# A change to a kernel

A Trainium2 kernel in raw Bass. Each change is traced through the code before it is run; then its result is given, and at the end why.

## The inputs

From the reference program:

~~~python
kernel_name = 'mk_gnn_resnorm_d2_gnn_r8_fb1a2a'
~~~

The reference program's inputs, by name, type and shape:

~~~text
x: float32 [12500, 128]
src: int32 [400000]
dst: int32 [400000]
edge_attr_64: float32 [400000, 64]
L0_gnn_W: float32 [128, 128]
L0_gnn_b: float32 [128]
L1_gnn_W: float32 [128, 128]
L1_gnn_att_src: float32 [128]
L1_gnn_att_dst: float32 [128]
L1_gnn_bias: float32 [128]
L1_gnn_We: float32 [64, 128]
L1_gnn_be: float32 [128]
~~~

## The kernel

This version passes the check below. Parts that the changes do not touch are left out, as marked.

~~~python
from contextlib import ExitStack
import concourse.bass as bass
from concourse import mybir
F32 = mybir.dt.float32
BF16 = mybir.dt.bfloat16
I32 = mybir.dt.int32
ALU = mybir.AluOpType
ACT = mybir.ActivationFunctionType
AX_X = mybir.AxisListType.X
P = 128
CHUNKS = 2
GE = CHUNKS * P
U = 8
# ... lines 14 to 16 left out
SLOPE = 0.2
# ... lines 18 to 24 left out
def after(eng, sem, count):
    if isinstance(count, int) and count <= 0:
        return
    eng.wait_ge(sem, count)
# ... lines 29 to 40 left out
def live(i, u, unroll, lag, total):
    return not isinstance(i, int) or 0 <= unroll * i + u - lag < total
def build(nc, x, src, dst, w0, b0, w1, att_src, att_dst, bias, out):
    N, D = x.shape
    E = src.shape[0]
    ET = E // P
    ETP = cdiv(ET, HT * HB) * HT * HB
    NB = cdiv(N, P)
    STEPS = cdiv(NB + 1, STEP)
    NC = STEPS * STEP
    NP = NC * P
    G = E // GE + NB
    G = cdiv(G, U) * U
# ... lines 54 to 62 left out
    def step_rows(t, s):
        return t[bass.ds(s * (STEP * P), STEP * P), :].rearrange("(q p) f -> p q f", p=P)
    def block_of(eng, g):
        return eng.value_load(group_block[0:1, BO + g:BO + g + 1], min_val=0, max_val=NB)
    def blocks_from(eng, engine, g, n):
        return nc.values_load_multi_w_load_instructions(
            group_block[0:1, bass.ds(BO + g, n)], engines=[engine], min_val=0, max_val=NB,
            skip_runtime_bounds_check_because="they are counts of at most NB ones")[1]
    with ExitStack() as ctx:
        def sb(name, shape, dt=F32, to=ctx):
            return to.enter_context(nc.sbuf_tensor(name, shape, dt))
        def psum(name, shape, dt=F32, to=ctx):
            return to.enter_context(nc.psum_tensor(name, shape, dt))
        def sem(name):
            return ctx.enter_context(nc.semaphore(name))
# ... lines 78 to 84 left out
        before = sb("before", [P, P])
# ... lines 86 to 90 left out
        group_block = sb("group_block", [1, BO + G], I32)
        group_edge = sb("group_edge", [1, G], I32)
        node3 = sb("node3", [P, NC, 3])
# ... lines 94 to 106 left out
        with ExitStack() as ph:
# ... lines 108 to 121 left out
            with nc.Block() as block:
# ... lines 123 to 153 left out
                def _(dve):
# ... lines 155 to 166 left out
                    nc.vector.tensor_scalar(before[:, :], earlier[:, :], TINY, 1.0, ALU.mult, ALU.add).then_inc(s_const, 1)
# ... lines 168 to 176 left out
                    dve.wait_ge(s_const, 12)
                    dve.wait_ge(s_split, 2)
                    def onehot(i, u):
                        b = HB * i + u
                        after(dve, s_counted, b - HB + 1)
                        for k, at, n in ((0, 0, P), (1, P, NB)):
                            last = nc.vector.tensor_tensor(
                                onehots[:, u, at:at + n, :], iota_rep[:, 0:n, :],
                                lohi[:, k, None, bass.ds(b * HT, HT)].broadcast_to([P, n, HT]), ALU.is_equal)
                        last.then_inc(s_onehot, 1)
                    ticks(dve, BATCHES, HB, 0, onehot)
                    high = ~(P - 1)
                    dve.wait_ge(s_load[1], 16)
                    nc.vector.tensor_scalar(bits[:, 1, :], dst_i[:, :], high, None, ALU.bitwise_and).then_inc(s_bits, 1)
                    nc.vector.tensor_scalar(bits[:, 2, :], src_i[:, :], high, None, ALU.bitwise_and).then_inc(s_bits, 1)
                    dve.wait_ge(s_bits, 4)
                    nc.vector.tensor_copy(parts[:, 0, :, 1], bits[:, 1, :]).then_inc(s_cast, 1)
                    nc.vector.tensor_copy(parts[:, 1, :, 1], bits[:, 0, :]).then_inc(s_cast, 1)
                    nc.vector.tensor_copy(parts[:, 0, :, 0], bits[:, 2, :]).then_inc(s_cast, 1)
                    dve.wait_ge(s_cast, 3)
                    nc.vector.tensor_scalar(bits[:, 0, :], src_i[:, :], P - 1, None, ALU.bitwise_and).then_inc(s_bits, 1)
                    dve.wait_ge(s_bits, 5)
                    nc.vector.tensor_copy(parts[:, 1, :, 0], bits[:, 0, :]).then_inc(s_cast, 1)
                    nc.vector.memset(pad_parts[:, 0, :, 0], float(N // P * P)).then_inc(s_cast, 1)
                    nc.vector.memset(pad_parts[:, 1, :, 0], float(N % P)).then_inc(s_cast, 1)
                    nc.vector.memset(pad_parts[:, 0, :, 1], float(2 * NP)).then_inc(s_cast, 1)
                    nc.vector.memset(pad_parts[:, 1, :, 1], 0.0).then_inc(s_cast, 1)
                    dve.wait_ge(s_counted, BATCHES)
                    nc.vector.tensor_copy(hist[:, 0:NB], ps_hist[:, :]).then_inc(s_hist, 1)
                @block.tensor
                def _(pe):
                    def count(i, u):
                        b = HB * i + u
                        pe.wait_ge(s_onehot, b + 1)
                        for j in range(HT):
                            last = nc.tensor.matmul(
                                ps_hist[:, :], onehots[:, u, 0:P, j], onehots[:, u, P:P + NB, j],
                                start=isinstance(i, int) and i == 0 and u == 0 and j == 0,
                                stop=isinstance(i, int) and b == BATCHES - 1 and j == HT - 1,
                                skip_group_check=True)
                        last.then_inc(s_counted, 1)
                    for t in range(HB):
                        count(0, t)
                    with pe.Fori(1, BATCHES // HB - 1) as i:
                        for u in range(HB):
                            count(i, u)
                    for u in range(HB):
                        count(BATCHES // HB - 1, u)
        s_w = sems("s_w_", 4)
        s_x = sems("s_x_", 2)
        s_xpad = sem("s_xpad")
        s_xt = sem("s_xt")
        s_xtc = sem("s_xtc")
        s_xw = sem("s_xw")
        s_xb = sem("s_xb")
        s_y = sem("s_y")
        s_deg = sem("s_deg")
        s_sqrt = sem("s_sqrt")
        s_dis = sem("s_dis")
        s_cnt = sem("s_cnt")
        s_ng = sem("s_ng")
        s_incl = sem("s_incl")
        s_past = sem("s_past")
        s_tab = sem("s_tab")
        s_tabc = sem("s_tabc")
# ... lines 242 to 248 stand in the diff
        with ExitStack() as ph:
            w0_sb = sb("w0_sb", [P, D], F32, ph)
            b0_bc = sb("b0_bc", [P, D], F32, ph)
            xs = sb("xs", [P, 2, STEP, D], F32, ph)
            xT = sb("xT", [P, 2, STEP * P], F32, ph)
            xb = sb("xb", [P, 2, STEP, D], F32, ph)
            root = sb("root", [P, NC], F32, ph)
            gi = sb("gi", [P, G], I32, ph)
            gf = sb("gf", [P, G], F32, ph)
            past = sb("past", [P, G], F32, ph)
            edge_base = sb("edge_base", [1, G], F32, ph)
            ng_i = sb("ng_i", [P, 2], I32, ph)
            ng = sb("ng", [P, 4], F32, ph)
            ps_xt = [psum(f"ps_xt{k}", [P, STEP * P], F32, ph) for k in range(2)]
            ps_xw = [psum(f"ps_xw{k}", [P, STEP, D], F32, ph) for k in range(2)]
            ps_cnt = psum("ps_cnt", [P, 2], F32, ph)
            ps_tab = psum("ps_tab", [P, GW], F32, ph)
            with nc.Block() as block:
                @block.gpsimd
                def _(pool):
                    nc.gpsimd.iota(gi[:, :], [[1, G]], base=0, channel_multiplier=0).then_inc(s_giota, 1)
                @block.sync
                def _(sp):
                    sp.dma_start(w0_sb[:, :], w0).then_inc(s_w[0], 16)
                    sp.dma_start(b0_bc[:, :], b0.rearrange("(o f) -> o f", o=1).broadcast_to([P, D])
                                 ).then_inc(s_w[1], 16)
                    def load(i, u):
                        s = 2 * i + u
                        after(sp, s_xt, s - 1)
                        if isinstance(i, int) and s == STEPS - 1:
                            sp.wait_ge(s_xpad, 1)
                            q = TAIL // P
                            if q:
                                sp.dma_start(xs[:, u, 0:q, :], x[N - TAIL:N - TAIL + q * P, :].rearrange(
                                    "(q p) f -> p q f", p=P)).then_inc(s_x[u], 16)
                            sp.dma_start(xs[0:TAIL - q * P, u, q, :], x[N - TAIL + q * P:N, :]).then_inc(s_x[u], 16)
                        else:
                            sp.dma_start(xs[:, u, :, :], step_rows(x, s)).then_inc(s_x[u], 16)
                    ticks(sp, STEPS, 2, 0, load)
                @block.tensor
                def _(pe):
                    pe.matmul(ps_cnt[0:NB, 0:1], hist[:, 0:NB], ones[:, 0:1], start=True, stop=True).then_inc(s_cnt, 1)
                    pe.wait_ge(s_ng, 3)
                    pe.matmul(ps_cnt[0:NB, 1:2], upto[0:NB, 0:NB], ng[0:NB, 1:2], start=True,
                              stop=True).then_inc(s_incl, 1)
                    pe.wait_ge(s_past, 1)
                    for c in range(GPARTS):
                        w = min(GW, G - c * GW)
                        for r, col in enumerate((ones[0:NB, 0:1], ng[0:NB, 2:3])):
                            after(pe, s_tabc, 2 * c + r)
                            pe.matmul(ps_tab[0:1, 0:w], col, past[0:NB, c * GW:c * GW + w], start=True,
                                      stop=True).then_inc(s_tab, 1)
                    def step(i, u):
                        s = 2 * i + u
                        if live(i, u, 2, 0, STEPS):
                            last = isinstance(i, int) and s == STEPS - 1
                            pe.wait_ge(s_x[u], 16 * (i + 1) + (16 if last and TAIL // P else 0))
                            after(pe, s_xtc, s - 1)
                            for q in range(STEP):
                                t = pe.transpose(ps_xt[u][:, q * P:(q + 1) * P], xs[:, u, q, :], ident[:, :])
                            t.then_inc(s_xt, 1)
                        if live(i, u, 2, 1, STEPS):
                            v = 1 - u
                            pe.wait_ge(s_xtc, s)
                            after(pe, s_xb, s - 2)
                            if isinstance(i, int) and s == 1:
# ... lines 315 to 321 left out
                def _(act):
                    act.wait_ge(s_deg, 1)
                    nc.scalar.activation(root[:, :], dis[:, :], ACT.Sqrt).then_inc(s_sqrt, 1)
                    def copy(i, u):
                        s = 2 * i + u
                        act.wait_ge(s_xt, s + 1)
                        after(act, s_xw, s - 1)
# ... lines 329 to 331 left out
                def _(dve):
# ... lines 333 to 343 left out
                    nc.vector.scalar_tensor_tensor(out=ng[0:NB, 2:3], in0=ng[0:NB, 1:2], scalar=-float(GE),
                                                   in1=ng[0:NB, 0:1], op0=ALU.mult, op1=ALU.add).then_inc(s_ng, 1)
# ... lines 346 to 353 left out
                    nc.vector.tensor_scalar(edge_base[0:1, :], gf[0:1, :], float(GE), None,
                                            ALU.mult).then_inc(s_past, 1)
                    dve.wait_ge(s_past, 2)
                    for c in range(GPARTS):
                        w = min(GW, G - c * GW)
# ... lines 359 to 371 left out
                    def scale(i, u):
# ... lines 373 to 377 left out
                        nc.vector.tensor_tensor(
                            y[:, bass.ds(s * (STEP * P), STEP * P)].rearrange("p (q f) -> p q f", f=D), xb[:, u, :, :],
                            dis[:, bass.ds(s * STEP, STEP)].unsqueeze(2).broadcast_to([P, STEP, D]),
                            ALU.mult).then_inc(s_y, 1)
# ... lines 382 to 404 left out
        s_msgc = sem("s_msgc")
        s_saved = sem("s_saved")
        s_scat = [sems(f"s_scat{v}_", CHUNKS) for v in range(4)]
        def copy_of(u, j):
            return (CHUNKS * u + j) % COPIES
        with ExitStack() as ph:
            rows = sb("rows", [2, U, GE, 2], BF16, ph)
            ones_bf = sb("ones_bf", [2, P], BF16, ph)
            cols = sb("cols", [P, U, 2 * CHUNKS], F32, ph)
            oh = sb("oh", [P, 2, CHUNKS, P], BF16, ph)
            same = sb("same", [P, 2, CHUNKS, P], BF16, ph)
            dup = sb("dup", [P, 2, CHUNKS], F32, ph)
            dup_i = sb("dup_i", [P, 2, CHUNKS], I32, ph)
            later = sb("later", [P, 2, CHUNKS], F32, ph)
            idx = sb("idx", [P, 4, CHUNKS], I32, ph)
            mix = sb("mix", [P, 2, CHUNKS * P], F32, ph)
            msg = sb("msg", [P, 4, CHUNKS, D], F32, ph)
            ps_bc = [psum(f"ps_bc{k}", [P, 512], F32, ph) for k in range(2)]
            ps_mix = [psum(f"ps_mix{k}", [P, CHUNKS * P], F32, ph) for k in range(2)]
            ps_msg = [psum(f"ps_msg{k}", [P, CHUNKS, D], F32, ph) for k in range(2)]
            with nc.Block() as block:
                @block.sync
                def _(sp):
                    def load(i, u):
                        g = U * i + u
                        first = sp.value_load(group_edge[0:1, bass.ds(g, 1)], min_val=0, max_val=E)
                        after(sp, s_bc, g - U + 1)
                        sp.dma_start(rows[:, u, :, :].rearrange("o e c -> o (e c)"),
                                     edges[:, bass.ds(first, GE), :].rearrange("o e c -> o (e c)")
                                     ).then_inc(s_row[u], 16)
                    ticks(sp, G, U, 0, load)
                @block.tensor
                def _(pe):
                    pe.wait_ge(s_ones, 1)
                    LB = 2
                    def tick(i, u, blocks=None):
                        t = U * i + u
                        if live(i, u, U, 0, G):
                            ps = ps_bc[u % 2]
                            after(pe, s_oh, t - 1)
                            pe.wait_ge(s_row[u], 16 * (i + 1))
                            for c in range(2):
                                for j in range(CHUNKS):
                                    k = GE + CHUNKS * c + j
                                    pe.matmul(ps[:, k:k + 1], rows[:, u, j * P:(j + 1) * P, c], ones_bf[:, 0:1],
                                              start=True, stop=True)
                            pe.matmul(ps[:, 0:GE], ones_bf[:, :], rows[:, u, :, 0], start=True,
                                      stop=True).then_inc(s_bc, 1)
                        if live(i, u, U, 1, G):
                            v = (u - 1) % 2
                            after(pe, s_mixc, t - 2)
                            pe.wait_ge(s_oh, t)
                            for j in range(CHUNKS):
                                m = pe.matmul(ps_mix[v][:, j * P:(j + 1) * P], oh[:, v, j, :], same[:, v, j, :],
                                              start=True, stop=True)
                            m.then_inc(s_mix, 1)
                        if live(i, u, U, LB, G):
                            v = u % 2
                            b = blocks[u] if blocks else block_of(pe, t - LB)
                            after(pe, s_msgc, t - 3)
                            pe.wait_ge(s_mixc, t - 1)
                            for j in range(CHUNKS):
                                m = pe.matmul(ps_msg[v][:, j, :], mix[:, v, j * P:(j + 1) * P],
                                              y[:, bass.ds(b * P, P)], start=True, stop=True)
                            m.then_inc(s_msg, 1)
# ... lines 470 to 476 stand in the diff
                        here, last = live(i, u, U, 0, G), live(i, u, U, 1, G)
                        v, w = u % 2, (u - 1) % 2
                        ps = ps_bc[v]
                        def matches(j):
                            nc.vector.scalar_tensor_tensor(
                                out=same[:, v, j, :], in0=ps[:, j * P:(j + 1) * P], scalar=cols[:, u, j:j + 1],
                                in1=before[:, :], op0=ALU.is_equal, op1=ALU.mult, accum_out=dup[:, v, j:j + 1])
                            return nc.vector.tensor_scalar(oh[:, v, j, :], iota_bf[:, :],
                                                           cols[:, u, CHUNKS + j:CHUNKS + j + 1], None, ALU.is_equal)
                        if here:
                            b = blocks[BO + u] if blocks else block_of(dve, t)
                            if u % 4 == 0:
                                after(dve, s_saved, 2 * i + u // 4 - 1)
                            dve.wait_ge(s_bc, t + 1)
                            nc.vector.tensor_copy(cols[:, u, 0:CHUNKS], ps[:, GE:GE + CHUNKS])
                            nc.vector.tensor_scalar(cols[:, u, CHUNKS:2 * CHUNKS], ps[:, GE + CHUNKS:GE + 2 * CHUNKS],
                                                    block_base[:, bass.ds(b, 1)], None, ALU.subtract).then_inc(s_cols, 1)
                        if last:
                            dve.wait_ge(s_oh, t)
                            nc.vector.tensor_copy(dup_i[:, w, :], dup[:, w, :]).then_inc(s_whole, 1)
                        if here:
                            after(dve, s_mix, t - 1)
                            dve.wait_ge(s_cols, t + 1)
                            matches(0)
                        if last:
                            dve.wait_ge(s_whole, t)
                            nc.vector.tensor_tensor(later[:, w, :], dup[:, w, :], dup_i[:, w, :],
                                                    ALU.not_equal).then_inc(s_later, 1)
                        if here:
                            for _ in range(1, CHUNKS):
                                m = matches(_)
                            m.then_inc(s_oh, 1)
                        if last:
                            v4 = (u - 1) % 4
                            for j in range(CHUNKS):
                                after(dve, s_scat[v4][j], 16 * uses(i, u, 5, 4))
                            dve.wait_ge(s_later, t)
                            nc.vector.scalar_tensor_tensor(out=idx[:, v4, :], in0=later[:, w, :], scalar=trash[:, 0:1],
                                                           in1=cols[:, (u - 1) % U, 0:CHUNKS], op0=ALU.mult,
                                                           op1=ALU.max).then_inc(s_idx, 1)
                    ticks(dve, G, U, 1, tick, lambda i: blocks_from(dve, mybir.EngineType.DVE, U * i - BO, U + BO))
                @block.scalar
                def _(act):
                    def tick(i, u):
                        t = U * i + u
                        if live(i, u, U, 0, G):
                            v = u % 2
                            after(act, s_msg, t - 1)
                            act.wait_ge(s_mix, t + 1)
                            nc.scalar.copy(mix[:, v, :], ps_mix[v][:, :]).then_inc(s_mixc, 1)
                            if u % 4 == 3:
                                act.wait_ge(s_cols, t + 1)
                                act.nop(nofuse=True)
                                nc.scalar.copy(edge_tab[:, bass.ds(4 * (t - 3), 16)],
                                               cols[:, u - 3:u + 1, :].rearrange("p s c -> p (s c)")
                                               ).then_inc(s_saved, 1)
                        if live(i, u, U, 1, G):
                            v, v4 = (u - 1) % 2, (u - 1) % 4
                            for j in range(CHUNKS):
                                after(act, s_scat[v4][j], 16 * uses(i, u, 5, 4))
                            act.wait_ge(s_msg, t)
                            nc.scalar.copy(msg[:, v4, :, :], ps_msg[v][:, :, :]).then_inc(s_msgc, 1)
                    ticks(act, G, U, 1, tick)
                @block.gpsimd
                def _(pool):
                    def tick(i, u):
# ... lines 543 to 545 left out
                        for j in range(CHUNKS):
                            after(pool, s_scat[(u - 2) % 4][j], 16 * uses(i, u, 2, 4))
                            pool.nop(nofuse=True)
                            pool.indirect_dma_start(
                                sums[copy_of(u, j)], bass.IndirectOffsetOnAxis(idx[:, u % 4, j:j + 1], 0),
                                msg[:, u % 4, j, :], None, compute_op=ALU.add).then_inc(s_scat[u % 4][j], 16)
                    ticks(pool, G, U, 0, tick)
                    for v in range(4):
                        for j in range(CHUNKS):
                            pool.wait_ge(s_scat[v][j], 16 * (G // 4))
# ... lines 556 to 576 left out
        with ExitStack() as ph:
# ... lines 578 to 594 left out
            with nc.Block() as block:
                @block.sync
                def _(sp):
# ... lines 598 to 600 left out
                    def load(i, u):
                        s = 2 * i + u
                        after(sp, s_res, 3 * (s - 1))
                        if isinstance(i, int) and s == STEPS - 1:
# ... lines 605 to 620 left out
                def _(act):
                    act.wait_ge(s_wt, 1)
                    nc.scalar.copy(w1t[:, :], ps_t[0][:, 0:D]).then_inc(s_wtc, 1)
                    def step(i, u):
# ... lines 625 to 628 left out
                        if live(i, u, 2, 1, STEPS):
                            v = 1 - u
                            act.wait_ge(s_x1t, s)
                            after(act, s_h, s - 2)
                            nc.scalar.copy(x1T[:, v, :], ps_t[v][:, :]).then_inc(s_x1tc, 1)
                            act.wait_ge(s_h, s)
                            if not isinstance(i, int) or s - 1 >= 2:
                                act.wait_ge(s_out1[v], 32 * (i if u else i - 1) if not isinstance(i, int)
                                            else 32 * ((s - 1) // 2))
                                after(act, s_hx1, s - 2)
# ... lines 639 to 647 left out
                def _(pe):
# ... lines 649 to 655 left out
                    def step(i, u):
                        s = 2 * i + u
                        if live(i, u, 2, 0, STEPS):
                            pe.wait_ge(s_x1n, STEP * (s + 1))
                            after(pe, s_x1tc, s - 1)
# ... lines 661 to 663 left out
                        if live(i, u, 2, 1, STEPS):
                            v = 1 - u
                            pe.wait_ge(s_x1tc, s)
                            after(pe, s_hxc, s - 2)
                            after(pe, s_node, 3 * (s - 2))
# ... lines 669 to 674 left out
                def _(dve):
# ... lines 676 to 679 left out
                    nc.vector.tensor_scalar(wcat[:, D:D + 2], ps_h[0][:, 0, 0:2], -1.0, None, ALU.mult).then_inc(s_wcat, 1)
                    def nodes(v, s):
                        dve.wait_ge(s_hxc, s + 1)
                        nc.vector.tensor_copy(node3[:, bass.ds(s * STEP, STEP), 2], hxs[:, v, :, D]).then_inc(s_node, 1)
                        nc.vector.tensor_copy(node3[:, bass.ds(s * STEP, STEP), 0], hxs[:, v, :, D + 1]).then_inc(s_node, 1)
                        dve.wait_ge(s_node, 3 * s + 2)
                        nc.vector.memset(hxs[:, v, :, D], 1.0).then_inc(s_hx1, 1)
                        dve.wait_ge(s_hx1, s + 1)
                        nc.vector.tensor_copy(
                            acc[:, bass.ds(s * (STEP * (P + 1)), STEP * (P + 1))].rearrange("p (q f) -> p q f", f=P + 1),
                            hxs[:, v, :, 0:D + 1]).then_inc(s_node, 1)
                    def step(i, u):
                        s = 2 * i + u
                        if live(i, u, 2, 0, STEPS):
                            tail = isinstance(i, int) and s == STEPS - 1
                            n = 1 + COPIES
                            dve.wait_ge(s_in[u], 16 * n * (i + 1) + (16 if tail and TAIL // P else 0))
                            r0, r1 = (res[:, u, k, :, :].rearrange("p q f -> p (q f)") for k in range(2))
                            r0q, r1q = (res[:, u, k, :, :] for k in range(2))
                            nc.vector.tensor_tensor(r0, cs[:, u, 0, :], cs[:, u, 1, :], ALU.add).then_inc(s_sum, 1)
                            nc.vector.tensor_tensor(r1, cs[:, u, 2, :], cs[:, u, 3, :], ALU.add).then_inc(s_sum, 1)
                            dve.wait_ge(s_sum, 3 * s + 2)
                            nc.vector.tensor_tensor(r0, r0, r1, ALU.add).then_inc(s_sum, 1)
                            dve.wait_ge(s_sum, 3 * s + 3)
                            nc.vector.tensor_tensor(r1, r0, y[:, bass.ds(s * (STEP * P), STEP * P)],
                                                    ALU.add).then_inc(s_res, 1)
                            dve.wait_ge(s_res, 3 * s + 1)
                            nc.vector.tensor_tensor(r0q, r1q, dis[:, bass.ds(s * STEP, STEP)].unsqueeze(2).broadcast_to(
                                [P, STEP, D]), ALU.mult).then_inc(s_res, 1)
                            dve.wait_ge(s_res, 3 * s + 2)
                            nc.vector.tensor_tensor(r1, r0, xs[:, u, :], ALU.add).then_inc(s_res, 1)
                            dve.wait_ge(s_res, 3 * s + 3)
                            for q in range(STEP):
                                nc.vector.bn_stats(stats[:, u, q, :], r1q[:, q, :]).then_inc(s_st, 1)
                            dve.wait_ge(s_st, STEP * (s + 1))
                            after(dve, s_ri, s - 1)
                            dve.nop(nofuse=True)
                            for q in range(STEP):
                                nc.vector.bn_aggr(mv[:, u, q, :], stats[:, u, q, :]).then_inc(s_ag, 1)
                            dve.wait_ge(s_rt, s + 1)
                            nc.vector.reciprocal(ri[:, u, :], rt[:, u, :]).then_inc(s_ri, 1)
                            dve.wait_ge(s_ri, s + 1)
                            if not isinstance(i, int) or s >= 2:
                                dve.wait_ge(s_out1[u], 32 * i)
                                after(dve, s_x1t, s - 1)
                            for q in range(STEP):
                                nc.vector.tensor_scalar(x1[:, u, q, :], r1q[:, q, :], mv[:, u, q, 0:1], ri[:, u, q:q + 1],
                                                        ALU.subtract, ALU.mult).then_inc(s_x1n, 1)
                        if live(i, u, 2, 1, STEPS):
                            nodes(1 - u, s - 1)
                    for t in range(2):
                        step(0, t)
                    with dve.Fori(1, (STEPS - 1) // 2) as i:
                        for u in range(2):
                            step(i, u)
                    nc.vector.memset(xs[:, (STEPS - 1) % 2, :], 0.0).then_inc(s_pad0, 1)
                    for t in range((STEPS - 1) // 2 * 2, STEPS + 1):
                        step(t // 2, t % 2)
                    dve.wait_ge(s_node, 3 * STEPS)
                    nc.vector.tensor_tensor(node3[:, :, 0], node3[:, :, 0], node3[:, :, 2], ALU.add).then_inc(s_node, 1)
                    dve.wait_ge(s_node, 3 * STEPS + 1)
                    nc.vector.scalar_tensor_tensor(out=node3[:, :, 1], in0=node3[:, :, 0], scalar=SLOPE,
                                                   in1=node3[:, :, 0], op0=ALU.mult, op1=ALU.min).then_inc(s_node, 1)
                    dve.wait_ge(s_node, 3 * STEPS + 2)
        yctx.close()
        s_ix = sem("s_ix")
        s_gath = sems("s_gath_", U)
# ... lines 747 to 753 stand in the diff
        s_shift = sem("s_shift")
        s_exp = sem("s_exp")
        s_we = sem("s_we")
        s_wec = sem("s_wec")
        s_agg = sem("s_agg")
        s_acc = sem("s_acc")
        with ExitStack() as ph:
            gidx = sb("gidx", [P, U, CHUNKS], I32, ph)
            dsts = sb("dsts", [P, U, CHUNKS], F32, ph)
            rows = sb("grows", [P, U, CHUNKS, HX], F32, ph)
            mask = sb("mask", [P, 4, CHUNKS, P], BF16, ph)
# ... lines 765 to 771 stand in the diff
            fade = sb("fade", [P, 4], F32, ph)
            we = sb("we", [P, 2, CHUNKS * P], F32, ph)
            ps_s = [psum(f"ps_s{k}", [P, CHUNKS * P], F32, ph) for k in range(4)]
            ps_w = [psum(f"ps_w{k}", [P, CHUNKS * P], F32, ph) for k in range(2)]
            ps_a = [psum(f"ps_a{k}", [P, P + 1], F32, ph) for k in range(2)]
            with nc.Block() as block:
                @block.gpsimd
                def _(pool):
                    def tick(i, u):
                        t = U * i + u
                        if u % 4 == 0:
                            pool.wait_ge(s_ix, 2 * i + u // 4 + 1)
                        after(pool, s_agg, t - U + 1)
                        pool.nop(nofuse=True)
                        for j in range(CHUNKS):
                            pool.indirect_dma_start(rows[:, u, j, :], None, hx,
                                                    bass.IndirectOffsetOnAxis(gidx[:, u, j:j + 1], 0)
                                                    ).then_inc(s_gath[u], 16)
                    ticks(pool, G, U, 0, tick)
                @block.scalar
                def _(act):
                    def tick(i, u):
                        t = U * i + u
                        if live(i, u, U, 0, G):
                            v = u % 2
                            after(act, s_sct, t - 1)
                            act.wait_ge(s_mask, t + 1)
                            act.wait_ge(s_gath[u], 16 * CHUNKS * (i + 1))
                            for j in range(CHUNKS):
                                a = nc.scalar.activation(sc[:, v, j, :], mask[:, u % 4, j, :], ACT.Identity,
                                                         bias=rows[:, u, j, D + 1:D + 2])
                            a.then_inc(s_sc, 1)
                        if live(i, u, U, 1, G):
                            v, w = (u - 1) % 2, (u - 1) % 4
                            after(act, s_we, t - 2)
                            after(act, s_acc, t - 4)
                            act.wait_ge(s_shift, t)
                            nc.scalar.activation(wt[:, v, :], lz[:, v, :], ACT.Exp, bias=new[:, v, 1:2], scale=-1.0)
                            nc.scalar.activation(fade[:, w:w + 1], drop[:, v, :], ACT.Exp).then_inc(s_exp, 1)
                        if live(i, u, U, 2, G):
                            v = u % 2
                            after(act, s_agg, t - 3)
                            act.wait_ge(s_we, t - 1)
                            nc.scalar.copy(we[:, v, :], ps_w[v][:, :]).then_inc(s_wec, 1)
                    ticks(act, G, U, 2, tick)
                @block.tensor
                def _(pe):
                    def tick(i, u):
                        t = U * i + u
                        if live(i, u, U, 0, G):
                            v = u % 2
                            after(pe, s_z, t - 3)
                            pe.wait_ge(s_sc, t + 1)
                            for j in range(CHUNKS):
                                m = pe.transpose(ps_s[u % 4][:, j * P:(j + 1) * P], sc[:, v, j, :], ident[:, :])
                            m.then_inc(s_sct, 1)
                        if live(i, u, U, 2, G):
                            v = u % 2
                            after(pe, s_wec, t - 3)
                            pe.wait_ge(s_exp, t - 1)
                            for j in range(CHUNKS):
                                m = pe.transpose(ps_w[v][:, j * P:(j + 1) * P], wt[:, v, j * P:(j + 1) * P],
                                                 ident[:, :])
                            m.then_inc(s_we, 1)
                        if live(i, u, U, 3, G):
                            v, w = (u - 3) % 2, (u - 3) % U
                            after(pe, s_acc, t - 4)
                            pe.wait_ge(s_wec, t - 2)
                            for j in range(CHUNKS):
                                m = pe.matmul(ps_a[v][:, :], we[:, v, j * P:(j + 1) * P], rows[:, w, j, 0:P + 1],
                                              start=(j == 0), stop=(j == CHUNKS - 1))
                            m.then_inc(s_agg, 1)
                    ticks(pe, G, U, 3, tick)
                @block.vector
                def _(dve):
                    LM, LA = 3, 6
                    def indices(g, at):
                        t4 = edge_tab[:, bass.ds(4 * g, 16)].rearrange("p (s c) -> p s c", c=2 * CHUNKS)
                        dve.nop(nofuse=True)
                        nc.vector.tensor_copy(gidx[:, at:at + 4, :], t4[:, :, 0:CHUNKS])
                        nc.vector.tensor_copy(dsts[:, at:at + 4, :], t4[:, :, CHUNKS:2 * CHUNKS]).then_inc(s_ix, 1)
                    def tick(i, u, blocks=None):
                        t = U * i + u
                        here, scored, summed = (live(i, u, U, lag, G) for lag in (0, LM, LA))
                        v, w = (u - LM) % 2, (u - LM) % 4
                        def masks(j):
                            return nc.vector.tensor_scalar(mask[:, u % 4, j, :], iota_bf[:, :], dsts[:, u, j:j + 1],
                                                           MASKED, ALU.not_equal, ALU.mult)
                        if here:
                            if u % 4 == 0:
                                dve.wait_ge(s_ix, 2 * i + u // 4 + 1)
                            after(dve, s_sc, t - 3)
                            masks(0)
# ... lines 865 to 889 stand in the diff
                                                           in1=ps_a[(u - LA) % 2][:, :],
                                                           op0=ALU.mult, op1=ALU.add).then_inc(s_acc, 1)
# ... lines 892 to 911 stand in the diff
        s_rd = sem("s_rd")
        s_xin = sems("s_xin_", 2)
        s_o = sem("s_o")
        s_os = sem("s_os")
        s_oa = sem("s_oa")
        s_ort = sem("s_ort")
        s_ori = sem("s_ori")
        s_on = sem("s_on")
        s_store = sems("s_store_", 2)
        with ExitStack() as ph:
            bias_bc = sb("bias_bc", [P, D], F32, ph)
            den = sb("den", [P, 2, NC], F32, ph)
            xs = sb("xs6", [P, 2, STEP, D], F32, ph)
            o = sb("o", [P, 2, 3, STEP, D], F32, ph)
            stats = sb("stats6", [P, 2, STEP, 6], F32, ph)
            mv = sb("mv6", [P, 2, STEP, 2], F32, ph)
            eps = sb("eps6", [P, 1], F32, ph)
            rt = sb("rt6", [P, 2, STEP], F32, ph)
            ri = sb("ri6", [P, 2, STEP], F32, ph)
            res = sb("res6", [P, 2, STEP, D], F32, ph)
            with nc.Block() as block:
                @block.sync
                def _(sp):
                    sp.dma_start(bias_bc[:, :], bias.rearrange("(o f) -> o f", o=1).broadcast_to([P, D])
                                 ).then_inc(s_bias, 16)
                    def load(i, u):
                        s = 2 * i + u
                        after(sp, s_o, 3 * (s - 1))
                        sp.dma_start(xs[:, u, :, :], step_rows(x1_dram, s)).then_inc(s_xin[u], 16)
                    ticks(sp, STEPS, 2, 0, load)
                @block.scalar
                def _(act):
                    def root(i, u):
                        s = 2 * i + u
                        act.wait_ge(s_oa, STEP * (s + 1))
                        nc.scalar.activation(rt[:, u, :], mv[:, u, :, 1], ACT.Sqrt, bias=eps[:, 0:1]).then_inc(s_ort, 1)
                        act.wait_ge(s_on, STEP * (s + 1))
                        if isinstance(i, int) and s == STEPS - 1:
                            q = TAIL // P
                            if q:
                                act.dma_start(out[N - TAIL:N - TAIL + q * P, :].rearrange("(q p) f -> p q f", p=P),
                                              res[:, u, 0:q, :]).then_inc(s_store[u], 16)
                            act.dma_start(out[N - TAIL + q * P:N, :], res[0:TAIL - q * P, u, q, :]
                                          ).then_inc(s_store[u], 16)
                        else:
                            act.dma_start(step_rows(out, s), res[:, u, :, :]).then_inc(s_store[u], 16)
                    ticks(act, STEPS, 2, 0, root)
                    act.wait_ge(s_store[1], 16 * (STEPS // 2))
                    act.wait_ge(s_store[0], 16 * cdiv(STEPS, 2) + (16 if TAIL // P else 0))
                @block.vector
                def _(dve):
                    nc.vector.memset(eps[:, :], EPS)
                    nc.vector.tensor_scalar(den[:, 0, :], acc[:, :].rearrange("p (b f) -> p b f", f=P + 1)[:, :, P],
                                            1e-16, None, ALU.add).then_inc(s_rd, 1)
                    dve.wait_ge(s_rd, 1)
                    nc.vector.reciprocal(den[:, 1, :], den[:, 0, :]).then_inc(s_rd, 1)
                    dve.wait_ge(s_rd, 2)
                    dve.wait_ge(s_bias, 16)
                    def step(i, u):
                        s = 2 * i + u
                        nc.vector.tensor_tensor(
                            o[:, u, 0, :, :],
                            acc[:, bass.ds(s * (STEP * (P + 1)), STEP * (P + 1))].rearrange(
                                "p (q f) -> p q f", f=P + 1)[:, :, 0:P],
                            den[:, 1, bass.ds(s * STEP, STEP)].unsqueeze(2).broadcast_to([P, STEP, D]),
                            ALU.mult).then_inc(s_o, 1)
# ... lines 978 to 987 left out
                        dve.nop(nofuse=True)
# ... lines 989 to 993 left out
                        if not isinstance(i, int) or s >= 2:
                            dve.wait_ge(s_store[u], 16 * i)
                        for q in range(STEP):
                            nc.vector.tensor_scalar(res[:, u, q, :], o[:, u, 2, q, :], mv[:, u, q, 0:1], ri[:, u, q:q + 1],
                                                    ALU.subtract, ALU.mult).then_inc(s_on, 1)
# ... lines 999 to 1014 left out
~~~

## The check

Each version is built for the chip and then run in the instruction-level simulator with its race detector on. The run must end, and the outputs must be finite and agree with the reference within bounds. A version can fail by a data race, a semaphore race, a deadlock, NaN or inf, wrong values, a read of memory that it has not written, or a refusal by the build. The simulator fills memory that was never written with NaN and refuses most reads of bytes that still belong to an earlier tile. The race detector takes semaphore waits and drains, with what follows from them, as order. Queue order serves between TensorE's matmuls and transposes, except in the row-tile case below; on another engine it does not order a compute instruction's write after an earlier compute instruction's read, whatever the distance. It also counts as data races, when nothing orders them, two engines on one PSUM bank and 32-partition quadrant, reads included; two matmuls from different row tiles of one tiling mode into one bank and quadrant; and two Pool instructions in which different Q7 cores both read or both write the same 16 partitions, the cores being counted from each operand's start partition. A wait on an engine's compute instruction covers its earlier compute instructions. Most reads of SBUF or PSUM bytes last written under another tensor's name are refused, padding included.

## Change 1, to the kernel above

~~~diff
--- before.py
+++ after.py
@@ -242,7 +242,7 @@
         s_giota = sem("s_giota")
         GW = 512
         GPARTS = cdiv(G, GW)
-        edge_tab = sb("edge_tab", [P, 4 * (G + 4)])
+        edge_tab = sb("edge_tab", [P, 4 * (G + U)])
         acc = sb("acc", [P, NC * (P + 1)])
         yctx = ExitStack()
         y = sb("y", [P, NC * P], F32, yctx)
@@ -470,7 +470,7 @@
                     ticks(pe, G, U, LB, tick, lambda i: blocks_from(pe, mybir.EngineType.PE, U * i - LB, U))
                 @block.vector
                 def _(dve):
-                    nc.vector.memset(edge_tab[:, 4 * G:4 * (G + 4)], 0.0)
+                    nc.vector.memset(edge_tab[:, 4 * G:4 * (G + U)], 0.0)
                     nc.vector.memset(ones_bf[:, :], 1.0).then_inc(s_ones, 1)
                     def tick(i, u, blocks=None):
                         t = U * i + u
@@ -747,7 +747,6 @@
         s_mask = sem("s_mask")
         s_sc = sem("s_sc")
         s_sct = sem("s_sct")
-        s_old = sem("s_old")
         s_z = sem("s_z")
         s_leaky = sem("s_leaky")
         s_new = sem("s_new")
@@ -765,7 +764,6 @@
             sc = sb("sc", [P, 2, CHUNKS, P], F32, ph)
             z = sb("z", [P, 2, CHUNKS * P], F32, ph)
             lz = sb("lz", [P, 2, CHUNKS * P], F32, ph)
-            old = sb("old", [P, 2, 3], F32, ph)
             new = sb("new", [P, 2, 2], F32, ph)
             drop = sb("drop", [P, 2, 1], F32, ph)
             wt = sb("wt", [P, 2, CHUNKS * P], F32, ph)
@@ -865,25 +863,21 @@
                         if scored:
                             g = t - LM
                             b = blocks[LA - LM + u] if blocks else block_of(dve, g)
+                            old = node3[:, bass.ds(b, 1), :].rearrange("p o c -> p (o c)")
+                            after(dve, s_exp, g - 1)
+                            dve.wait_ge(s_sct, g + 1)
                             after(dve, s_new, g)
-                            if not isinstance(i, int):
-                                dve.nop(nofuse=True)
-                            nc.vector.tensor_copy(old[:, v, :], node3[:, bass.ds(b, 1), :].rearrange("p o c -> p (o c)")
-                                                  ).then_inc(s_old, 1)
                         if here:
                             masks(1).then_inc(s_mask, 1)
                         if scored:
-                            after(dve, s_exp, g - 1)
-                            dve.wait_ge(s_sct, g + 1)
-                            dve.wait_ge(s_old, g + 1)
-                            nc.vector.tensor_scalar(z[:, v, :], ps_s[w][:, :], old[:, v, 2:3], old[:, v, 0:1],
+                            nc.vector.tensor_scalar(z[:, v, :], ps_s[w][:, :], old[:, 2:3], old[:, 0:1],
                                                     ALU.add, ALU.min, accum_out=new[:, v, 0:1]).then_inc(s_z, 1)
                         if summed:
                             h = t - LA
                             w2 = (u - LA) % 4
                             c = blocks[u] if blocks else block_of(dve, h)
                             a = acc[:, bass.ds(c * (P + 1), P + 1)]
-                            if isinstance(i, int):
+                            if not scored:
                                 after(dve, s_acc, h)
                             dve.wait_ge(s_agg, h + 1)
                             nc.vector.scalar_tensor_tensor(out=a, in0=a, scalar=fade[:, w2:w2 + 1],
@@ -892,20 +886,21 @@
                         if scored:
                             dve.wait_ge(s_z, g + 1)
                             nc.vector.scalar_tensor_tensor(out=new[:, v, 1:2], in0=new[:, v, 0:1], scalar=SLOPE,
-                                                           in1=new[:, v, 0:1], op0=ALU.mult, op1=ALU.min)
-                            nc.vector.scalar_tensor_tensor(out=lz[:, v, :], in0=z[:, v, :], scalar=SLOPE,
-                                                           in1=z[:, v, :], op0=ALU.mult, op1=ALU.min
+                                                           in1=new[:, v, 0:1], op0=ALU.mult, op1=ALU.min
                                                            ).then_inc(s_leaky, 1)
                             dve.wait_ge(s_leaky, g + 1)
-                            nc.vector.tensor_tensor(drop[:, v, :], new[:, v, 1:2], old[:, v, 1:2],
+                            nc.vector.scalar_tensor_tensor(out=lz[:, v, :], in0=z[:, v, :], scalar=SLOPE,
+                                                           in1=z[:, v, :], op0=ALU.mult, op1=ALU.min)
+                            nc.vector.tensor_tensor(drop[:, v, :], new[:, v, 1:2], old[:, 1:2],
                                                     ALU.subtract).then_inc(s_shift, 1)
                             nc.vector.tensor_copy(node3[:, bass.ds(b, 1), 0:2].rearrange("p o c -> p (o c)"),
                                                   new[:, v, :]).then_inc(s_new, 1)
-                        if here and u % 4 == 3 and not (isinstance(i, int) and t + 1 >= G):
-                            for k in range(4):
-                                after(dve, s_gath[(u + 1 + k) % U], 16 * CHUNKS * (i + (u + 1) // U))
-                            indices(t + 1, (u + 1) % U)
-                    indices(0, 0)
+                        if here and u % 4 == 3 and not (isinstance(i, int) and t + U - 3 >= G):
+                            for k in range(u - 3, u + 1):
+                                dve.wait_ge(s_gath[k], 16 * CHUNKS * (i + 1))
+                            indices(t + U - 3, u - 3)
+                    for g in range(0, U, 4):
+                        indices(g, g)
                     ticks(dve, G, U, LA, tick,
                           lambda i: blocks_from(dve, mybir.EngineType.DVE, U * i - LA, U + LA - LM))
         s_bias = sem("s_bias")
~~~

### Trace

1. The diff, hunk by hunk.
- Hunk 1: `edge_tab` grows from `4 * (G + 4)` to `4 * (G + 8)` columns.
- Hunk 2: the pad memset of `edge_tab` covers the wider pad.
- Hunk 3: `s_old` is removed.
- Hunk 4: the tile `old` is removed.
- Hunk 5: `old` becomes a view of `node3[:, b, :]`. The copy and its nop go. The waits on `s_exp`, `s_sct`, `s_new` stand before `masks(1)`. `z` takes pointer scalars from `node3`. The `s_acc` wait runs under `not scored` in place of `isinstance(i, int)`.
- Hunk 6: `s_leaky` moves to the `new[:, v, 1:2]` instruction, `lz` moves behind the wait, `drop` reads `node3`. `indices` prefetches five groups ahead into slots `u - 3..u`; the prologue fills all 8 slots. Touched: `gidx`, `dsts`, `s_gath`, `s_ix`.

2. `edge_tab` size and range. Growth is 16 columns, 64 bytes a partition. `indices(g)` reads columns `4g..4g+15`. If a loop trip reaches `t = G - 1`, `g = G + 4`, the last column is `4G + 31`, inside `4 * (G + 8)` and covered by the memset. In bounds and written.

3. VectorE order of one full tick after the change: [wait `s_ix`], wait `s_sc >= t-3`, `masks(0)`, waits `s_exp >= g-1`, `s_sct >= g+1`, `s_new >= g`, `masks(1)` (+`s_mask`), `z` (+`s_z`), wait `s_agg`, acc update (+`s_acc`), wait `s_z >= g+1`, `new1` (+`s_leaky`), wait `s_leaky >= g+1`, `lz`, `drop` (+`s_shift`), `node3` copy (+`s_new`), [`indices`].

4. Reads of `node3` by `z`. Is group `g-1`'s write ordered before them, when both groups share block `b`? `after(dve, s_new, g)` waits for the copy of group `g-1` and stands before `z`. For `g = 0` the bytes come from the earlier block, which ends on `dve.wait_ge(s_node, 3 * STEPS + 2)`, under the same name. `b <= NB < NC`. Closed.

5. Legality. `z` has one PSUM tensor input and two fp32 pointer scalars in SBUF at a register offset; both scalars share a dtype, as the Trainium skill, "DVE: scalar operands, raw-bit mode, write accounting and state across instructions", requires. `drop` has two SBUF inputs, both from partition 0. The register-sliced scalar form appears at `block_base[:, bass.ds(b, 1)]`; whether the builder limits the rearranged form, the Trainium skill does not say.

6. The removed waits. `s_old` is gone with its only increment. The dropped nop stood between waits and an instruction; three waits now stand before `masks(1)` (before `z` in epilogue ticks). No printed line shows a limit on that. Moving `s_sct >= t-2` ahead of `masks(1)` at tick `t`: it needs ScalarE `sc` of group `t-3`, which needs `s_mask >= t-2` (tick `t-3`) and `s_sct >= t-4`. `s_exp >= t-4` is group `t-5`, which needs `s_shift` from tick `t-2`, `s_acc >= t-8`, `s_we >= t-6`. ScalarE issues that exp in its tick `t-4`, after `s_mask >= t-3`. All of these precede tick `t`; no cycle.

7. The `s_acc` wait. Acc update of `h` reads and writes `a`, possibly the same block as `h-1`. In a scored tick, `s_new >= g` waits for the last scored instruction of tick `t-1`, which follows the acc update of `h-1` on VectorE; a wait covers the engine's earlier instructions. In unscored ticks (`t = G+3..G+5`) the explicit `after(dve, s_acc, h)` runs. At `t = 6`, `h = 0`, nothing precedes. Ordered in every tick.

8. `new`, `lz`, `drop`. `new1` reads `new[:, v, 0:1]` after `s_z`. `drop` and the copy read `new[:, v, 1:2]` after `s_leaky >= g+1`. `lz` reads `z` after `s_z`. ScalarE waits `s_shift >= t`, and `drop` follows `lz`, so `lz` is covered. Overwriting `lz[v]`, `drop[v]`, `new[v]` of group `g-2` is behind `s_exp >= g-1`, and for `new[v]`, which the `node3` copy reads too, also behind `s_new >= g`. `z[v]` rewrite at `g+2` is behind `s_new >= g+2`, which covers `lz` of `g`. These close.

9. The pair `drop` and the `node3` copy. `drop` is now `tensor_tensor(drop[:, v, :], new[:, v, 1:2], old[:, 1:2], ALU.subtract).then_inc(s_shift, 1)`, and `old[:, 1:2]` is `node3[:, b, 1]`. The next instruction is `tensor_copy(node3[:, bass.ds(b, 1), 0:2]..., new[:, v, :])`, which writes `node3[:, b, 0]` and `node3[:, b, 1]`. Is the read ordered before the write? Before the change `node3` was read in this block only by the copy into `old`, and `dve.wait_ge(s_old, g + 1)` closed it. Now column 0, read by `z`, is closed by `dve.wait_ge(s_z, g + 1)`. Column 1 is read by `drop`, and both lines are printed back to back with no wait on `s_shift` between them. The last VectorE wait, `s_leaky >= g+1`, covers only instructions up to `new1`. The check gives queue order no weight for a write after a read on VectorE. Both use the same `b`, so the bytes always coincide, first at tick `t = 3`, `g = 0`. This is an unordered write after read.

10. `indices` counts. Prologue: `s_ix` reaches 2 (groups 0-3, 4-7). Tick 3 writes groups 8-11 into slots 0-3 (`s_ix = 3`); tick 8 waits `2*1 + 0 + 1 = 3`. Tick 7 writes groups 12-15 into slots 4-7 (4); tick 12 waits 4. The last needed call is at `t = G-9`, groups `G-4..G-1`; the guard skips static ticks from `t = G-5`. Counts agree, and extra loop increments come after every needed one.

11. Overwriting `gidx` and `dsts`. `gidx` slots `u-3..u` are rewritten after `s_gath[k] >= 32 * (i + 1)`, both gathers of each slot in trip `i`. Those gathers need `s_ix` from a trip earlier and `s_agg >= t-7`, which VectorE passed at tick `t` by waiting `s_agg >= t-5`; no deadlock. `dsts[:, u]` is read by `masks(0)` and `masks(1)` in the same tick, before `z`; in scored ticks the wait `s_z >= g+1` covers them. Every `u % 4 == 3` tick with `here` has `t >= 3` and is scored. Closed by that wait.

12. Weighing. Sizes, counts and cross-engine waits hold. The write of `node3[:, b, 1]` after its read by `drop` in step 9 has no wait between and occurs for every scored group on every schedule, first at tick 3 of the attention phase. A refusal at build is possible only through unseen builder rules and ranks below. In program order the values would be unchanged, so the forecast is a report of a data race on `node3`.

Verdict before the run: it fails with a data race (chance of passing: 6 in 100).

### Result

The version failed with a data race.

~~~text
RaceCondition: Single-core race (core 0)
WRITE(node3) without proper synchronization with prior op READ(node3) which is DVE instruction #17242, but this WRITE is only synchronized with DVE instructions through #17240.
Prior Instruction I-3512 : DVE TensorTensor out=[dt.float32@drop_set:[[2, 128], [1, 1]]] in=[dt.float32@new_set+1:[[4, 128], [1, 1]], dt.float32@node3_set:R[DVE_tmp_3517][[300, 128], [1, 1]]] op=AluOpType.subtract  update:S[s_shift]++1
Current Instruction I-3519 : DVE TensorCopy out=[dt.float32@node3_set:R[DVE_tmp_3506][[300, 128], [1, 2]]] in=[dt.float32@new_set:[[4, 128], [1, 2]]]  update:S[s_new]++1
~~~

## Trying a fix

Step 9 found this fault: #17242 is `drop` (I-3512), reading `node3` column 1; I-3519 is the copy that writes it, synchronized only through #17240, the `s_leaky` instruction. The repair makes that copy wait for `drop`'s own `s_shift` increment.

~~~diff
--- before.py
+++ after.py
@@ -894,4 +894,5 @@
                             nc.vector.tensor_tensor(drop[:, v, :], new[:, v, 1:2], old[:, 1:2],
                                                     ALU.subtract).then_inc(s_shift, 1)
+                            dve.wait_ge(s_shift, g + 1)
                             nc.vector.tensor_copy(node3[:, bass.ds(b, 1), 0:2].rearrange("p o c -> p (o c)"),
                                                   new[:, v, :]).then_inc(s_new, 1)
~~~

`drop` raises `s_shift` once per scored group, so `g + 1` is the count that group `g` reaches; the wait also covers `lz`. It depends only on VectorE work already issued, so no cycle arises. `z`'s read of column 0 stays behind `s_z`, and `s_new` still orders the next group. What remains is an unseen limit on the extra register-valued wait, or a second race hidden by the first; both seem unlikely. Chance of passing: 88 in 100.

The patched version passed the check.

The run confirms that `dve.wait_ge(s_shift, g + 1)` orders `drop`'s read before the write-back, without a deadlock or a second reported fault; the patched version was not run on a chip. It cures the fault, because the wait names the reading instruction's own increment. It gives up the freedom of the write-back to overlap `lz` and `drop`; the direct view of `node3` and the deeper prefetch stay.

## Why change 1 failed

The deciding rule is the one stated in the check: outside TensorE, queue order does not order a compute instruction's write after an earlier compute instruction's read. Before the change, this block read `node3` only in the copy into `old`, and `dve.wait_ge(s_old, g + 1)` covered that read.

The Trainium skill, "VectorE: DVE Perf Modes", reports stale same-engine reads after a write, which is the opposite order. Harm on a chip from this pair is therefore unsettled.

The trace in hindsight. The forecast before the first run was right, and steps 9 and 12 decided it. Step 5's doubt about a rearranged, register-sliced pointer scalar and step 6's question about three waits ahead of one instruction are settled for this kernel: the version built and ran, and the patched version keeps both. Step 2's last-trip case and step 10's split between static and looped ticks rested on `ticks`, which is left out; the patched version keeps those lines and passed.

To carry over. When a staging copy is replaced by a direct view of a tensor that the same engine, other than TensorE, writes back, check that every read of the overwritten bytes is ordered before the write-back by a semaphore wait or a drain, or by what follows from one.
